# A change to a kernel

A Trainium2 kernel in Tile for eight cores. Each change is traced through the code before it is run; then its result is given, and at the end why.

## The inputs

From the reference program:

~~~python
kernel_name = 'mk_flamingo_gated_d2_seqx_r4_f7f0a2'
~~~

The reference program's inputs, by name, type and shape, before any split over the cores:

~~~text
x: bfloat16 [8, 256, 256]
ctx_1024: bfloat16 [8, 120, 256]
mask_Bx1x1xS2_ff0: bfloat16 [8, 1, 1, 120]
g_xattn: bfloat16 [2]
g_ffn: bfloat16 [2]
L0_xattn_Wq: bfloat16 [256, 256]
L0_xattn_bq: bfloat16 [256]
L0_xattn_Wk: bfloat16 [256, 256]
L0_xattn_bk: bfloat16 [256]
L0_xattn_Wv: bfloat16 [256, 256]
L0_xattn_bv: bfloat16 [256]
L0_xattn_Wo: bfloat16 [256, 256]
L0_xattn_bo: bfloat16 [256]
L0_ffn_router_w: bfloat16 [256, 8]
L0_ffn_w_gate: bfloat16 [8, 256, 688]
L0_ffn_w_up: bfloat16 [8, 256, 688]
L0_ffn_w_down: bfloat16 [8, 688, 256]
L1_xattn_Wq: bfloat16 [256, 256]
L1_xattn_bq: bfloat16 [256]
L1_xattn_Wk: bfloat16 [256, 256]
L1_xattn_bk: bfloat16 [256]
L1_xattn_Wv: bfloat16 [256, 256]
L1_xattn_bv: bfloat16 [256]
L1_xattn_Wo: bfloat16 [256, 256]
L1_xattn_bo: bfloat16 [256]
L1_ffn_router_w: bfloat16 [8, 256]
L1_ffn_w1_all: bfloat16 [8, 256, 256]
L1_ffn_w2_all: bfloat16 [8, 256, 256]
~~~

## The kernel

This version passes the check below.

~~~python
from concourse import bass, mybir
from concourse.libnrt import get_dma_mask_from_physical, logical_to_physical_core_id
from concourse.libnrt import PhysicalAddress
F32 = mybir.dt.float32
BF = mybir.dt.bfloat16
HF = mybir.dt.float16
ACT = mybir.ActivationFunctionType
ALU = mybir.AluOpType
AX = mybir.AxisListType
POOL = mybir.EngineType.Pool
ALL8 = ("core_a", "core_b", "hbm")
P = 128
NK = 120
I0 = 688
HS = 1.0 / 64
PE, DVE, ACTE, POOL_ = "pe", "dve", "act", "pool"
URGENT = (0, 5)
LAT = {"pe": 0.19, "dve": 0.17, "act": 0.16, "pool": 0.17}
class Buf:
    def __init__(self, make=None, ring=None, psum=False, ready=0.0, tile=None):
        self.make, self.ring, self.psum, self.ready, self.tile = make, ring, psum, ready, tile
        self.writer, self.readers, self.users, self.pending = None, [], [], 0
    def __getitem__(self, i):
        if self.tile is None:
            self.tile = self.make()
        return self.tile[i]
class Plan:
    def __init__(self, rings):
        self.ops, self.rings, self.prio = [], rings, 0
    def op(self, eng, dur, fn, r=(), w=()):
        o = dict(eng=eng, dur=dur, fn=fn, prio=(self.prio, len(self.ops)), deps=set(), ready=0.0, new=[], bufs=set())
        for b in r:
            o["ready"] = max(o["ready"], b.ready)
            if b.writer is not None:
                o["deps"].add(b.writer)
            if b.psum:
                o["deps"].update(b.readers)
        for b in w:
            if b.writer is not None:
                o["deps"].add(b.writer)
            elif b.ring and not b.users:
                o["new"].append(b)
            o["deps"].update(b.readers)
        i = len(self.ops)
        o["i"] = i
        for b in r:
            b.readers.append(i)
        for b in w:
            b.writer, b.readers = i, []
        for b in list(r) + list(w):
            if i not in b.users:
                b.users.append(i)
            o["bufs"].add(b)
        o["deps"].discard(i)
        self.ops.append(o)
        return o
    def order(self):
        ops = self.ops
        n = len(ops)
        end = [None] * n
        left = [len(o["deps"]) for o in ops]
        outs = [[] for _ in ops]
        for i, o in enumerate(ops):
            for d in o["deps"]:
                outs[d].append(i)
            for b in o["bufs"]:
                b.pending = len(b.users)
        free = {PE: 0.0, DVE: 0.0, ACTE: 0.0, POOL_: 0.0}
        slots = {k: [0.0] * v for k, v in self.rings.items()}
        rel = {}
        avail = {e: [] for e in free}
        for i, o in enumerate(ops):
            if not left[i]:
                avail[o["eng"]].append(i)
        seq = []
        def ready(i):
            o = ops[i]
            t = o["ready"]
            for d in o["deps"]:
                p = ops[d]
                t = max(t, end[d] + (0.1 if p["eng"] == o["eng"] and p["eng"] != PE else
                                     0.0 if p["eng"] == o["eng"] else LAT[p["eng"]]))
            for b in o["new"]:
                if not slots[b.ring]:
                    return None
                t = max(t, min(slots[b.ring]))
            return t
        while len(seq) < n:
            best = None
            for e, lst in avail.items():
                cand = [(max(t, free[e]), i) for i in lst for t in (ready(i),) if t is not None]
                if not cand:
                    continue
                t0 = min(c[0] for c in cand)
                t, i = min((c for c in cand if c[0] <= t0 + 0.03), key=lambda c: ops[c[1]]["prio"])
                urgent = [c for c in cand if ops[c[1]]["prio"][0] in URGENT and
                          ops[c[1]]["prio"][0] < ops[i]["prio"][0] and c[0] < t0 + 0.8 * ops[i]["dur"]]
                if urgent:
                    t, i = min(urgent)
                if best is None or t < best[0]:
                    best = (t, i)
            assert best is not None, [(i, o["eng"], o["prio"], [b.ring for b in o["new"]]) for e in avail.values() for i in e for o in (ops[i],)]
            t, i = best
            o = ops[i]
            avail[o["eng"]].remove(i)
            for b in o["new"]:
                slots[b.ring].remove(min(slots[b.ring]))
            if o["eng"] == PE and t < 5.3:
                o["dur"] *= 1.65
            end[i] = t + o["dur"]
            o["start"] = t
            free[o["eng"]] = end[i]
            for b in o["bufs"]:
                b.pending -= 1
                rel[b] = max(rel.get(b, 0.0), end[i] + LAT[o["eng"]])
                if b.ring and not b.pending:
                    slots[b.ring].append(rel[b])
            for k in outs[i]:
                left[k] -= 1
                if not left[k]:
                    avail[ops[k]["eng"]].append(k)
            seq.append(i)
        return sorted(seq, key=lambda i: (ops[i]["start"], i))
    def emit(self, warm, windows):
        t = 0.6
        make, windows = windows
        tile, on = None, windows[0][0] is None
        windows = list(windows)
        for i in self.order():
            o = self.ops[i]
            if o["eng"] == PE:
                if windows and i == windows[0][1]["i"]:
                    on, tile = False, None
                    windows.pop(0)
                while t < o["start"] - (0.2 if t > 6.0 else -0.1):
                    if on:
                        if tile is None:
                            tile = make()
                        warm(tile)
                    t += 0.107 if t < 5.2 else 0.068
                t = max(t, o["start"]) + o["dur"]
            o["fn"]()
            if windows and windows[0][0] is not None and i == windows[0][0]["i"]:
                on = True
                t = max(t, o["start"] + o["dur"] + 0.25)
def input_shard_spec():
    return {
        "x": (ALL8, None, None),
        "ctx_1024": (ALL8, None, None),
        "mask_Bx1x1xS2_ff0": (ALL8, None, None, None),
    }
def kernel(tc, ins, outs):
    nc = tc.nc
    V, S, G, T = nc.vector, nc.scalar, nc.gpsimd, nc.tensor
    out = outs[0]
    with (
        tc.sbuf_pool(name="const", bufs=1) as cp,
        tc.sbuf_pool(name="work", bufs=2) as wp,
        tc.psum_pool(name="attn", bufs=3) as ap,
        tc.psum_pool(name="ffn", bufs=4) as fp,
        tc.psum_pool(name="acc", bufs=1) as dp,
    ):
        rings = {"a": 3, "f": 4, "d": 1}
        plan = Plan(rings)
        marks = {"f0": [], "f1": []}
        op = plan.op
        def psum(pool, shape, dt=F32):
            pl = {"a": ap, "f": fp, "d": dp}[pool]
            return Buf(lambda: pl.tile(shape, dt, tag=pool, name="ps_" + pool), ring=pool, psum=True)
        def work(tag, shape, dt, bufs=2):
            rings[tag] = bufs
            return Buf(lambda: wp.tile(shape, dt, tag=tag, name=tag, bufs=bufs), ring=tag)
        def const(name, shape, dt):
            return Buf(tile=cp.tile(shape, dt, name=name))
        clock = {"t": 1.2, "sync": 0.3, "scalar": 0.3, "gpsimd": 0.9}
        def load(buf, sel, src, eng, n):
            getattr(nc, eng).dma_start(sel, src)
            clock[eng] += 0.57
            clock["t"] = max(clock["t"], clock[eng] + (0.9 if eng != "gpsimd" else 0.6)) + max(n / 340e3, 0.02)
            buf.ready = max(buf.ready, clock["t"] + (0.6 if eng != "gpsimd" else 2.3))
        W = {}
        def load_w(key, name, eng):
            W[key] = const(name, [P, 2, 256], BF)
            load(W[key], W[key][:], ins[name][:, :].rearrange("(c p) n -> p c n", p=P), eng, 131072)
        X = const("X", [P, 2, 256], BF)
        load(X, X[:], ins["x"][:, :, :].rearrange("o (t p) d -> p (o t) d", p=P), "sync", 131072)
        ctx = const("ctx", [NK, 256], BF)
        load(ctx, ctx[:], ins["ctx_1024"][0, :, :], "scalar", 61440)
        load_w("k0", "L0_xattn_Wk", "sync")
        load_w("q0", "L0_xattn_Wq", "scalar")
        mhalf = const("mhalf", [P, 1], F32)
        V.memset(mhalf[:], -0.5)
        S.activation(cp.tile([P, 1], F32, name="tbl")[:], mhalf[:], ACT.Tanh)
        ident = const("ident", [P, P], BF)
        V.memset(ident[:], 0.0)
        G.affine_select(out=ident[:], in_=ident[:], compare_op=ALU.not_equal, fill=1.0, base=0,
                        pattern=[[-1, P]], channel_multiplier=1)
        ident.ready = 1.4
        brow = [const(f"brow{l}", [3, 256], BF) for l in range(2)]
        borow = [const(f"borow{l}", [1, 256], BF) for l in range(2)]
        mB = const("mB", [P, NK], BF)
        gin = const("gin", [P, 4], BF)
        RW0 = const("RW0", [P, 2, 8], BF)
        RW1r = const("RW1r", [8, 256], BF)
        def load_bias(l, i, eng):
            load(brow[l], brow[l][i:i + 1, :], ins[f"L{l}_xattn_b{'qkv'[i]}"][:].unsqueeze(0), eng, 512)
        load_bias(0, 1, "gpsimd")
        load_bias(0, 0, "gpsimd")
        load_bias(0, 2, "gpsimd")
        brow[0].ready = 3.6
        load(mB, mB[:], ins["mask_Bx1x1xS2_ff0"][0, 0, 0, :].partition_broadcast(P), "sync", 61440)
        load_w("v0", "L0_xattn_Wv", "scalar")
        load_w("o0", "L0_xattn_Wo", "sync")
        load(gin, gin[:, 0:2], ins["g_xattn"][:].partition_broadcast(P), "scalar", 20000)
        load(gin, gin[:, 2:4], ins["g_ffn"][:].partition_broadcast(P), "scalar", 20000)
        load(borow[0], borow[0][:], ins["L0_xattn_bo"][:].unsqueeze(0), "sync", 512)
        load(RW0, RW0[:], ins["L0_ffn_router_w"][:, :].rearrange("(c p) e -> p c e", p=P), "sync", 37000)
        WG, WU, WD, WD4, WD5 = [], [], [], [], []
        def load_pair(p):
            e = 2 * p
            for lst, w, n in ((WG, "L0_ffn_w_gate", "WG"), (WU, "L0_ffn_w_up", "WU")):
                t = const(f"{n}{p}", [P, 4, I0], BF)
                load(t, t[:], ins[w][e:e + 2, :, :].rearrange("e (k p) n -> p (e k) n", p=P), "sync", 704512)
                lst.append(t)
            wd = ins["L0_ffn_w_down"]
            d = const(f"WD{p}", [P, 2, 4, 256], BF)
            for i in range(2):
                load(d, d[:, i], wd[e + i, 0:512, :].rearrange("(c p) n -> p c n", p=P), "sync", 262144)
            d4 = const(f"WD4{p}", [112, 2, 256], BF)
            load(d4, d4[:], wd[e:e + 2, 512:624, :].rearrange("e p n -> p e n"), "sync", 114688)
            d5 = const(f"WD5{p}", [P, 256], BF)
            for i in range(2):
                load(d5, d5[64 * i:64 * i + 64, :], wd[e + i, 624:688, :], "sync", 32768)
            WD.append(d)
            WD4.append(d4)
            WD5.append(d5)
        for n, k in (("L1_xattn_Wk", "k1"), ("L1_xattn_Wq", "q1"), ("L1_xattn_Wv", "v1"), ("L1_xattn_Wo", "o1")):
            load_w(k, n, "sync")
        for i in range(3):
            load_bias(1, i, "sync")
        load(borow[1], borow[1][:], ins["L1_xattn_bo"][:].unsqueeze(0), "sync", 512)
        load(RW1r, RW1r[:], ins["L1_ffn_router_w"][:, :], "sync", 4096)
        load_pair(0)
        load_pair(1)
        load_pair(2)
        load_pair(3)
        W1 = const("W1", [P, 8, 2, 256], BF)
        W2 = const("W2", [P, 8, 2, 256], BF)
        for e in range(0, 8, 4):
            for wt, n in ((W1, "L1_ffn_w1_all"), (W2, "L1_ffn_w2_all")):
                load(wt, wt[:, e:e + 4].rearrange("p e k n -> p (e k) n"),
                     ins[n][e:e + 4, :, :].rearrange("e (k p) n -> p (e k) n", p=P), "sync", 524288)
        ones = const("ones", [P, P], BF)
        V.memset(ones[:], 1.0)
        dummy = const("dummy", [P, 256], BF)
        V.memset(dummy[:], 0.0)
        KF, KM, VA, WQ, WO, bcol = [None, None], [None, None], [None, None], [None, None], [None, None], [None, None]
        for l in range(2):
            KM[l] = const(f"KM{l}", [P, 2, 2, NK], BF)
            KF[l] = [const(f"KF{l}{j}", [P, 2, 2, P], BF) for j in range(4)]
            for j in range(4):
                if l == 0:
                    V.memset(KF[l][j][:], 0.0)
                else:
                    plan.prio = 2.5
                    op(POOL_, 0.5, lambda j=j: G.memset(KF[1][j][:], 0.0), [Buf(ready=6.0)], [KF[1][j]])
            VA[l] = const(f"VA{l}", [NK, 16, 17], HF)
            V.memset(VA[l][:, :, 16:17], 1.0)
        EV = [cp.tile([P, 7, 256], BF, name=f"EV{t}") for t in range(2)]
        def pe(n, cols):
            return n * (cols * 0.000515 + 0.003)
        def dve(n):
            return 0.067 + n / 960.0
        def dve2(n):
            return 0.067 + n / 1920.0
        def act(n):
            return 0.053 + n / 1200.0
        def pool(n):
            return 0.13 + 0.0019 * n
        def layernorm(x, xb, centre=False):
            st, mv = work("bnst", [P, 6], F32), work("bnmv", [P, 2], F32)
            ve, rs = work("ve", [P, 1], F32), work("rs", [P, 1], F32)
            xn = work("xn", [P, 256], HF)
            op(DVE, 0.335, lambda: V.bn_stats(st[:], x()), [xb], [st])
            op(DVE, 0.075, lambda: V.bn_aggr(mv[:], st[:]), [st], [mv])
            op(DVE, 0.07, lambda: V.tensor_scalar(ve[:], mv[:, 1:2], 1e-5, None, op0=ALU.add), [mv], [ve])
            op(POOL_, 0.505, lambda: G.tensor_tensor(rs[:], ve[:], mhalf[:], op=ALU.pow), [ve, mhalf], [rs])
            if centre:
                op(DVE, 0.323, lambda: V.tensor_scalar(xn[:], x(), mv[:, 0:1], None, op0=ALU.subtract), [xb, mv], [xn])
                return xn, rs
            op(DVE, 0.323, lambda: V.tensor_scalar(xn[:], x(), mv[:, 0:1], rs[:], op0=ALU.subtract, op1=ALU.mult),
               [xb, mv, rs], [xn])
            return xn
        def transposed(xn, pl):
            ps = psum(pl, [P, 2, P], HF)
            xt = work("xT", [P, 2, P], HF, 4)
            def f():
                for c in range(2):
                    T.transpose(ps[:, c, :], xn[:, c * P:(c + 1) * P], identh[:])
            op(PE, pe(2, 128), f, [xn, identh], [ps])
            op(DVE, 0.2, lambda: V.tensor_copy(xt[:], ps[:]), [ps], [xt])
            return xt
        def bias_cols(l):
            tp = psum("f" if l == 0 else "a", [P, 2, 4], BF)
            bcol[l] = const(f"bcol{l}", [P, 2, 3], F32)
            def f():
                for c in range(2):
                    T.transpose(tp[:, c, 0:3], brow[l][:, c * P:(c + 1) * P], ident[0:3, 0:3])
            op(PE, pe(2, 10), f, [brow[l], ident], [tp])
            op(DVE, 0.07, lambda: V.tensor_copy(bcol[l][:], tp[:, :, 0:3]), [tp], [bcol[l]])
        def kv_setup(l, wk, wv):
            kps = psum("a" if l else "f", [P, 2, NK])
            vps = psum("a" if l else "f", [NK, 256])
            def fk():
                for g in range(2):
                    for c in range(2):
                        T.matmul(kps[:, g, :], lhsT=wk[:, c, g * P:(g + 1) * P], rhs=ctxT[:, c, :],
                                 start=c == 0, stop=c == 1)
            def fv():
                for c in range(2):
                    T.matmul(vps[:], lhsT=ctxT[:, c, :], rhs=wv[:, c, :], start=c == 0, stop=c == 1)
            op(PE, pe(4, NK), fk, [wk, ctxT], [kps])
            bm = const(f"bm{l}", [P, 2, 2], F32)
            op(DVE, 0.07, lambda: V.tensor_tensor(bm[:], bcol[l][:, :, 1:2].to_broadcast([P, 2, 2]),
                                                  pm[:].unsqueeze(1).to_broadcast([P, 2, 2]), op=ALU.mult),
               [bcol[l], pm], [bm])
            for g in range(2):
                for par in range(2):
                    if (l == 0 and g and par) or (l and g):
                        op(DVE, 0.31, lambda g=g, par=par: V.tensor_scalar(
                            KM[l][:, g, par, 0:NK], kps[:, g, :], bcol[l][:, g, 1:2], pm[:, par:par + 1],
                            op0=ALU.add, op1=ALU.mult), [kps, bcol[l], pm], [KM[l]])
                        continue
                    op(ACTE, 0.34, lambda g=g, par=par: S.activation(
                        KM[l][:, g, par, 0:NK], kps[:, g, :], ACT.Identity, bias=bm[:, g, par:par + 1],
                        scale=pm[:, par:par + 1]), [kps, bm, pm], [KM[l]])
            for j in range(4):
                r = slice(32 * j, 32 * j + 32)
                op(POOL_, 0.6, lambda r=r, j=j: G.tensor_copy(KF[l][j][r, :, :, 0:NK], KM[l][r]),
                   [KM[l]], [KF[l][j]])
            op(PE, pe(2, 256), fv, [wv, ctxT], [vps])
            op(ACTE, act(256), lambda: S.copy(VA[l][:, :, 0:16], vps[:].rearrange("k (h r) -> k h r", r=16)),
               [vps], [VA[l]])
        last_pt = [None]
        brow_o = [const(f"browo{l}", [1, 256], HF) for l in range(2)]
        def out_bias(l, pl):
            ps = psum(pl, [1, 256])
            bv = const(f"bv{l}", [P, 2], HF)
            op(DVE, 0.07, lambda: V.tensor_copy(bv[:], bcol[l][:, :, 2]), [bcol[l]], [bv])
            def f():
                T.matmul(ps[:], lhsT=ones[0:1, 0:1], rhs=borow[l][:], start=True, stop=False)
                for c in range(2):
                    T.matmul(ps[:], lhsT=bv[:, c:c + 1], rhs=WO[l][:, c, :], start=False, stop=c == 1)
            op(PE, pe(3, 256), f, [ones, borow[l], bv, WO[l]], [ps])
            op(ACTE, act(256), lambda: S.copy(brow_o[l][:], ps[:]), [ps], [brow_o[l]])
        def attention(l, x, xb, xt, name, pl, plq, plst, after=()):
            qps = psum(plq, [P, 2, P])
            qt = work("QT", [P, 2, P], HF)
            def fq():
                for g in range(2):
                    for c in range(2):
                        T.matmul(qps[:, g, :], lhsT=WQ[l][:, c, g * P:(g + 1) * P], rhs=xt[:, c, :],
                                 start=c == 0, stop=c == 1)
            op(PE, pe(4, 128), fq, [WQ[l], xt], [qps])
            op(DVE, dve(256), lambda: V.tensor_tensor(qt[:], qps[:], bcol[l][:, :, 0:1].to_broadcast([P, 2, P]),
                                                      op=ALU.add), [qps, bcol[l]], [qt])
            nmx, pt = [], []
            sall = [psum(pl, [P, 4, NK]) for j in range(4)]
            def fm(js):
                for j in js:
                    T.matmul(sall[j][:].rearrange("p a k -> p (a k)"), lhsT=ones[:],
                             rhs=mneg[:].rearrange("p a k -> p (a k)"), start=True, stop=False)
            if l == 0:
                for j in range(4):
                    op(PE, pe(1, 480), lambda j=j: fm((j,)), [mneg, ones] + ([] if pl == "a" else [xt, qt, *after]), [sall[j]])
            for j in range(4):
                sps = sall[j]
                nm = work(f"nmx{j}", [P, 4], BF)
                def fs(j=j, sps=sps):
                    r = slice(32 * j, 32 * j + 32)
                    for g in range(2):
                        T.matmul(sps[:, 2 * g:2 * g + 2, :], lhsT=qt[r, g, :], rhs=KM[l][r, g, :, 0:NK],
                                 start=l == 1, stop=l == 1 or g == 1)
                op(PE, pe(2, 80), fs, [qt, KM[l]], [sps])
                op(DVE, 0.565, lambda nm=nm, sps=sps: V.tensor_reduce(out=nm[:], in_=sps[:], axis=AX.X, op=ALU.max,
                                                                      negate=True), [sps], [nm])
                nmx.append(nm)
            early = plst != pl
            st = [psum(plst, [P, 4, P]) for j in range(4)]
            def fkq(j, start, stop):
                for a in range(4):
                    T.matmul(st[j][:, a, :], lhsT=KF[l][j][:, a // 2, a % 2, :], rhs=qt[:, a // 2, :],
                             start=start and a == 0, stop=stop and a == 3)
            def fnm(j, start, stop):
                for a in range(4):
                    T.matmul(st[j][:, a, :], lhsT=nmx[j][:, a:a + 1].to_broadcast([P, P]), rhs=ident[:],
                             start=start and a == 0, stop=stop and a == 3)
            for j in range(4):
                sps = st[j]
                if early:
                    op(PE, pe(4, 128), lambda j=j: fkq(j, True, False), [KF[l][j], qt, *after], [st[j]])
                    op(PE, pe(4, 128), lambda j=j: fnm(j, False, True), [nmx[j], ident], [sps])
                else:
                    op(PE, pe(8, 128), lambda j=j: (fnm(j, True, False), fkq(j, False, True)),
                       [nmx[j], ident, KF[l][j], qt], [sps])
                p_ = work(f"PT{j}", [NK, 4, P], HF)
                def fe(sps=sps, p_=p_):
                    if l == 0:
                        S.activation(p_[:], sps[0:NK, :, :], ACT.Exp, scale=0.25, bias=mcol[0:NK, :])
                    else:
                        S.activation(p_[:], sps[0:NK, :, :], ACT.Exp, scale=0.25)
                op(ACTE, act(512) + (0.093 if l == 0 else 0), fe, [sps] + ([mcol] if l == 0 else []), [p_])
                pt.append(p_)
                last_pt[0] = p_
            ops = psum(pl, [P, 16, 17])
            for j in range(4):
                def fo(j=j):
                    for a in range(4):
                        h = 8 * (a // 2) + 2 * j + a % 2
                        T.matmul(ops[:, h, :], lhsT=pt[j][:, a, :], rhs=VA[l][:, h, :], start=True, stop=True)
                op(PE, 0.11, fo, [pt[j], VA[l]], [ops])
            rec = work("rec", [P, 16, 1], F32)
            on = work("on", [P, 16, 16], HF)
            op(DVE, 0.17, lambda: V.reciprocal(rec[:], ops[:, :, 16:17]), [ops], [rec])
            op(DVE, dve(256), lambda: V.tensor_tensor(on[:], ops[:, :, 0:16], rec[:].to_broadcast([P, 16, 16]),
                                                      op=ALU.mult), [ops, rec], [on])
            tps = psum(pl, [P, 2, P], HF)
            ot = work("OT", [P, 2, P], HF)
            def ft():
                onf = on[:].rearrange("p h r -> p (h r)")
                for c in range(2):
                    T.transpose(tps[:, c, :], onf[:, c * P:(c + 1) * P], identh[:])
            op(PE, pe(2, 128), ft, [on, identh], [tps])
            op(DVE, 0.2, lambda: V.tensor_copy(ot[:], tps[:]), [tps], [ot])
            aps = psum(pl, [P, 256])
            op(PE, pe(1, 256), lambda: T.matmul(aps[:], lhsT=ones[0:1, :], rhs=brow_o[l][:], start=True, stop=False),
               [ones, brow_o[l], on], [aps])
            def fa():
                for c in range(2):
                    T.matmul(aps[:], lhsT=ot[:, c, :], rhs=WO[l][:, c, :], start=False, stop=c == 1)
            op(PE, pe(2, 256), fa, [ot, WO[l]], [aps])
            x1 = const(f"x1_{name}", [P, 256], F32)
            op(DVE, 0.4, lambda: V.scalar_tensor_tensor(out=x1[:], in0=aps[:], scalar=tg[:, l:l + 1], in1=x(),
                                                        op0=ALU.mult, op1=ALU.add), [aps, tg, xb], [x1])
            return x1
        def router(l, xt, rw, pl, inv=None, groups=((0, 4, True), (4, 8, True))):
            lps = psum(pl, [P, 8])
            mx, nm = work("mx", [P, 8], F32), work("nm", [P, 1], F32)
            e, z = work("e", [P, 8], F32), work("z", [P, 1], F32)
            em, s2 = work("em", [P, 8], F32), work("s2", [P, 1], F32)
            rs, c = work("rr", [P, 1], F32), work("c", [P, 8], HF)
            def fl():
                for k in range(2):
                    T.matmul(lps[:], lhsT=xt[:, k, :], rhs=rw[:, k, :], start=k == 0, stop=k == 1)
            op(PE, 0.06, fl, [xt, rw], [lps])
            op(DVE, 0.073, lambda: V.max(mx[:], lps[:]), [lps], [mx])
            if inv is None:
                op(DVE, 0.07, lambda: V.tensor_scalar(nm[:], mx[:, 0:1], -1.0, None, op0=ALU.mult), [mx], [nm])
                op(ACTE, 0.2, lambda: S.activation(e[:], lps[:], ACT.Exp, bias=nm[:], accum_out=z[:]),
                   [lps, nm], [e, z])
            else:
                op(DVE, 0.07, lambda: V.tensor_scalar(nm[:], mx[:, 0:1], inv[:], -1.0, op0=ALU.mult, op1=ALU.mult),
                   [mx, inv], [nm])
                op(ACTE, 0.2, lambda: S.activation(e[:], lps[:], ACT.Exp, bias=nm[:], scale=inv[:]),
                   [lps, nm, inv], [e, z])
            op(DVE, 0.135, lambda: V.scalar_tensor_tensor(out=em[:], in0=lps[:], scalar=mx[:, 1:2], in1=e[:],
                                                          op0=ALU.is_ge, op1=ALU.mult, accum_out=s2[:]),
               [lps, mx, e], [em, s2])
            if l == 0:
                op(DVE, 0.07, lambda: V.scalar_tensor_tensor(out=s2[:], in0=z[:], scalar=1e-6, in1=s2[:],
                                                             op0=ALU.mult, op1=ALU.add), [z, s2], [s2])
            op(DVE, 0.08, lambda: V.reciprocal(rs[:], s2[:]), [s2], [rs])
            op(DVE, 0.13, lambda: V.tensor_scalar(c[:], em[:], rs[:], None, op0=ALU.mult), [em, rs], [c])
            cB = {}
            for lo, hi, copy in groups:
                n = hi - lo
                ps = psum(pl, [P, n, P])
                def fb(lo=lo, n=n, ps=ps):
                    for i in range(n):
                        T.matmul(ps[:, i, :], lhsT=c[:, lo + i:lo + i + 1].to_broadcast([P, P]), rhs=identh[:],
                                 start=True, stop=True)
                op(PE, pe(n, 128), fb, [c, identh], [ps])
                t = ps
                if copy:
                    t = work(f"cB{lo}_{n}", [P, n, P], HF)
                    op(ACTE, act(n * P), lambda t=t, ps=ps: S.copy(t[:], ps[:]), [ps], [t])
                for e_ in range(lo, hi):
                    cB[e_] = t, e_ - lo, copy
            return cB
        def scaled_x(xt, cB, e):
            xe = work("xe", [P, 2, P], HF, 6)
            t, k, _ = cB[e]
            op(POOL_, 0.625, lambda: G.tensor_tensor(xe[:], xt[:], t[:, k:k + 1, :].to_broadcast([P, 2, P]),
                                                     op=ALU.mult), [xt, t], [xe])
            return xe
        GP, UP = [None] * 4, [None] * 4
        def proj_op(ps, i, w, wb, xb):
            def f():
                for k in range(2):
                    T.matmul(ps[:, i, :], lhsT=w(k), rhs=xb[:, k, :], start=k == 0, stop=k == 1)
            op(PE, pe(2, 128), f, [wb, xb], [ps])
        def ffn0(half, xt, cB, x1, dst):
            acc = psum("d", [P, 256])
            first = [True]
            def down(hb, h, wb, w, last=False):
                def f(first=first[0]):
                    T.matmul(acc[:], lhsT=h(), rhs=w, start=first, stop=last)
                first[0] = False
                o = op(PE, pe(1, 256), f, [hb, wb], [acc])
                marks["f0"].append(o)
            for p in range(4):
                wg, wu = WG[p], WU[p]
                if GP[p] is None:
                    for lst, w, n in ((GP, wg, "G"), (UP, wu, "U")):
                        t = const(f"{n}P{p}", [P, 2, 2, 64], BF)
                        op(DVE, 0.135, lambda t=t, w=w: V.tensor_copy(
                            t[:], w[:, :, 624:688].rearrange("p (e k) n -> p k e n", k=2)), [w], [t])
                        lst[p] = t
                hs = []
                late = half == 0 and p == 0
                xes = [xt if late else scaled_x(xt, cB, 2 * p + i) for i in range(2)]
                for i in range(2):
                    gps, ups = psum("f", [P, 4, P]), psum("f", [P, 4, P])
                    for a in range(4):
                        proj_op(gps, a, lambda k, i=i, a=a, wg=wg: wg[:, 2 * i + k, a * P:a * P + P], wg, xt)
                    t, a_ = work("tnh", [P, 4, P], F32), work("sg", [P, 4, P], HF)
                    uc, h = work("uc", [P, 4, P], HF), work(f"h{half}", [P, 4, P], HF, 4)
                    op(ACTE, act(512), lambda t=t, g=gps: S.activation(t[:], g[:], ACT.Tanh, scale=0.5), [gps], [t])
                    op(DVE, dve(512), lambda t=t, g=gps, a_=a_: V.scalar_tensor_tensor(
                        out=a_[:], in0=t[:], scalar=1.0, in1=g[:], op0=ALU.add, op1=ALU.mult), [t, gps], [a_])
                    for a in range(4):
                        proj_op(ups, a, lambda k, i=i, a=a, wu=wu: wu[:, 2 * i + k, a * P:a * P + P], wu, xes[i])
                    op(ACTE, act(512), lambda uc=uc, u=ups: S.activation(uc[:], u[:], ACT.Copy, scale=HS / 2),
                       [ups], [uc])
                    if i == 0:
                        op(POOL_, 1.12, lambda h=h, a_=a_, uc=uc: G.tensor_tensor(h[:], a_[:], uc[:], op=ALU.mult),
                           [a_, uc], [h])
                    else:
                        op(DVE, dve2(512), lambda h=h, a_=a_, uc=uc: V.tensor_tensor(h[:], a_[:], uc[:], op=ALU.mult),
                           [a_, uc], [h])
                    if late:
                        h0, h = h, work(f"h{half}", [P, 4, P], HF, 4)
                        t = cB[0][0]
                        op(DVE, dve2(512), lambda h=h, h0=h0, t=t, i=i: V.tensor_tensor(
                            h[:], h0[:], t[:, i:i + 1, :].to_broadcast([P, 4, P]), op=ALU.mult), [h0, t], [h])
                    hs.append(h)
                gps, ups = psum("f", [P, 3, P]), psum("f", [P, 3, P])
                for i in range(2):
                    proj_op(gps, i, lambda k, i=i, wg=wg: wg[:, 2 * i + k, 512:640], wg, xt)
                proj_op(gps, 2, lambda k, p=p: GP[p][:, k].rearrange("p e n -> p (e n)"), GP[p], xt)
                for i in range(2):
                    proj_op(ups, i, lambda k, i=i, wu=wu: wu[:, 2 * i + k, 512:640], wu, xes[i])
                proj_op(ups, 2, lambda k, p=p: UP[p][:, k].rearrange("p e n -> p (e n)"), UP[p], xt)
                t, a_ = work("tnh3", [P, 3, P], F32), work("sg3", [P, 3, P], HF)
                uc, w5 = work("uc3", [P, 2, P], HF), work("w5", [P, P], HF)
                h4, h5 = work(f"h4{half}", [P, 2, P], HF), work(f"h5{half}", [P, P], HF)
                op(ACTE, act(384), lambda t=t, g=gps: S.activation(t[:], g[:], ACT.Tanh, scale=0.5), [gps], [t])
                op(DVE, dve(384), lambda t=t, g=gps, a_=a_: V.scalar_tensor_tensor(
                    out=a_[:], in0=t[:], scalar=1.0, in1=g[:], op0=ALU.add, op1=ALU.mult), [t, gps], [a_])
                op(ACTE, act(256), lambda uc=uc, u=ups: S.activation(uc[:], u[:, 0:2, :], ACT.Copy, scale=HS / 2),
                   [ups], [uc])
                def f5(w5=w5, ups=ups, p=p):
                    for i in range(2):
                        r = slice(64 * i, 64 * i + 64)
                        e = 2 * p + i
                        V.scalar_tensor_tensor(out=w5[r], in0=ups[r, 2, :], scalar=HS / 2, in1=cB[e][0][r, cB[e][1], :],
                                               op0=ALU.mult, op1=ALU.mult)
                op(DVE, 0.4, f5, [ups, cB[2 * p][0]], [w5])
                op(DVE, dve2(256), lambda h4=h4, a_=a_, uc=uc: V.tensor_tensor(h4[:], a_[:, 0:2, :], uc[:], op=ALU.mult),
                   [a_, uc], [h4])
                op(DVE, dve2(128), lambda h5=h5, a_=a_, w5=w5: V.tensor_tensor(h5[:], a_[:, 2, :], w5[:], op=ALU.mult),
                   [a_, w5], [h5])
                if late:
                    g4, h4 = h4, work(f"h4{half}", [P, 2, P], HF)
                    op(DVE, dve2(256), lambda h4=h4, g4=g4, t=cB[0][0]: V.tensor_tensor(
                        h4[:], g4[:], t[:, 0:2, :], op=ALU.mult), [g4, cB[0][0]], [h4])
                for i in range(2):
                    for k in range(4):
                        down(hs[i], lambda h=hs[i], k=k: h[:, k, :], WD[p], WD[p][:, i, k, :])
                for i in range(2):
                    down(h4, lambda h4=h4, i=i: h4[0:112, i, :], WD4[p], WD4[p][:, i, :])
                down(h5, lambda h5=h5: h5[:], WD5[p], WD5[p][:], last=p == 3)
            op(DVE, 0.4, lambda: V.scalar_tensor_tensor(out=dst[:], in0=acc[:], scalar=tgs[:, 2:3], in1=x1[:],
                                                        op0=ALU.mult, op1=ALU.add), [acc, tgs, x1], [dst])
        def ffn1(half, xt, cB, x3, scale, dst, dstv):
            acc = psum("d", [P, 256])
            prio = plan.prio
            for e in range(8):
                ps = psum("f", [P, 2, P])
                r, h0 = work("relu", [P, 2, P], HF, 5), work(f"hq{half}", [P, 2, P], BF, 8)
                h = work(f"hr{half}", [P, 2, P], BF, 4)
                t, k_, fast = cB[e]
                for i in range(2):
                    plan.prio = prio - 0.4
                    proj_op(ps, i, lambda k, e=e, i=i: W1[:, e, k, i * P:(i + 1) * P], W1, xt)
                plan.prio = prio
                op(ACTE, act(256), lambda r=r, ps=ps: S.activation(r[:], ps[:], ACT.Relu, scale=0.125), [ps], [r])
                if e in (1, 4, 6):
                    op(POOL_, 0.625, lambda r=r, h0=h0: G.tensor_tensor(h0[:], r[:], r[:], op=ALU.mult), [r], [h0])
                else:
                    op(DVE, dve2(256), lambda r=r, h0=h0: V.tensor_tensor(h0[:], r[:], r[:], op=ALU.mult), [r], [h0])
                op(DVE, (dve2 if fast else dve)(256), lambda h=h, h0=h0, t=t, k_=k_: V.tensor_tensor(
                    h[:], h0[:], t[:, k_:k_ + 1, :].to_broadcast([P, 2, P]), op=ALU.mult), [h0, t], [h])
                def f(e=e, h=h):
                    for i in range(2):
                        T.matmul(acc[:], lhsT=h[:, i, :], rhs=W2[:, e, i, :], start=e == 0 and i == 0,
                                 stop=e == 7 and i == 1)
                o = op(PE, pe(2, 256), f, [h, W2], [acc])
                if e == 0:
                    marks["f1"].append(o)
            o = op(DVE, 0.4, lambda: V.scalar_tensor_tensor(out=dstv(), in0=acc[:], scalar=scale[:], in1=x3[:],
                                                        op0=ALU.mult, op1=ALU.add), [acc, scale, x3], [dst])
            marks["f1"].append(o)
        identh = const("identh", [P, P], HF)
        pm = const("pm", [P, 2], F32)
        mneg = const("mneg", [P, 4, NK], BF)
        mcol = const("mcol", [NK, 1], F32)
        tg, tgs = const("tg", [P, 4], F32), const("tgs", [P, 4], F32)
        ctxT = const("ctxT", [P, 2, NK], BF)
        WQ[0], WO[0] = W["q0"], W["o0"]
        plan.prio = 1
        op(DVE, 0.1, lambda: V.tensor_copy(identh[:], ident[:]), [ident], [identh])
        op(DVE, 0.2, lambda: V.tensor_reduce(out=pm[:], in_=ident[:].rearrange("p (j t r) -> p t j r", t=2, r=16),
                                             axis=AX.XY, op=ALU.add), [ident], [pm])
        plan.prio = 0
        xn0 = layernorm(lambda: X[:, 0, :], X)
        plan.prio = 1
        tp = psum("f", [P, 2, NK], BF)
        def fct():
            for c in range(2):
                T.transpose(tp[:, c, :], ctx[:, c * P:(c + 1) * P], ident[0:NK, 0:NK])
        op(PE, pe(2, NK), fct, [ctx, ident], [tp])
        op(DVE, 0.19, lambda: V.tensor_copy(ctxT[:], tp[:]), [tp], [ctxT])
        bias_cols(0)
        op(DVE, 0.2, lambda: V.tensor_scalar(mneg[:], mB[:].unsqueeze(1).to_broadcast([P, 4, NK]), -4.0e9 / P, None,
                                             op0=ALU.mult), [mB], [mneg])
        kv_setup(0, W["k0"], W["v0"])
        mps = psum("f", [NK, 1])
        op(PE, 0.03, lambda: T.matmul(mps[:], lhsT=mneg[0:1, 0, :], rhs=ones[0:1, 0:1], start=True, stop=True),
           [mneg, ones], [mps])
        op(DVE, 0.07, lambda: V.tensor_scalar(mcol[:], mps[:], 0.25 * P, None, op0=ALU.mult), [mps], [mcol])
        plan.prio = 1.5
        out_bias(0, "f")
        plan.prio = 2
        op(ACTE, 0.1, lambda: S.activation(tg[:], gin[:], ACT.Tanh), [gin], [tg])
        op(DVE, 0.07, lambda: V.tensor_scalar(tgs[:], tg[:], 1.0 / HS, None, op0=ALU.mult), [tg], [tgs])
        plan.prio = 9
        for t in range(2):
            op(POOL_, 1.53, lambda t=t: G.memset(EV[t][:], 0.0), [Buf(ready=9.0 + 2 * t)], [])
        x1, x2, x3, xT1, cBs = [None] * 2, [None] * 2, [None] * 2, [None] * 2, [None] * 2
        for t in range(2):
            plan.prio = 0 if t == 0 else 2
            pl = "f" if t else "a"
            xn = layernorm(lambda: X[:, 1, :], X) if t else xn0
            x1[t] = attention(0, lambda t=t: X[:, t, :], X, transposed(xn, "f"), f"0{t}", pl, "f", "f",
                          [last_pt[0]] if t else ())
            xT1[t] = transposed(layernorm(lambda t=t: x1[t][:], x1[t]), pl)
            cBs[t] = router(0, xT1[t], RW0, pl)
        def setup1():
            bias_cols(1)
            def wtrans(key, eng):
                src = W[key]
                dst = const("wT" + key, [P, 2, 256], BF)
                ps = psum("a", [P, 2, 2, P], BF)
                def f():
                    for c in range(2):
                        for r in range(2):
                            T.transpose(ps[:, c, r, :], src[:, r, c * P:(c + 1) * P], ident[:])
                op(PE, pe(4, 128), f, [src, ident], [ps])
                if eng == DVE:
                    op(DVE, 0.33, lambda: V.tensor_copy(dst[:], ps[:].rearrange("p c r n -> p c (r n)")), [ps], [dst])
                else:
                    op(ACTE, act(512), lambda: S.copy(dst[:], ps[:].rearrange("p c r n -> p c (r n)")), [ps], [dst])
                return dst
            wk = wtrans("k1", DVE)
            wv = wtrans("v1", ACTE)
            kv_setup(1, wk, wv)
            WQ[1] = wtrans("q1", ACTE)
            WO[1] = wtrans("o1", DVE)
            out_bias(1, "a")
            rw = const("RW1", [P, 2, 8], BF)
            ps = psum("a", [P, 2, 8], BF)
            def f():
                for c in range(2):
                    T.transpose(ps[:, c, :], RW1r[:, c * P:(c + 1) * P], ident[0:8, 0:8])
            op(PE, 0.06, f, [RW1r, ident], [ps])
            op(DVE, 0.07, lambda: V.tensor_copy(rw[:], ps[:]), [ps], [rw])
            return rw
        OUT = cp.tile([P, 2, 256], BF, name="OUT")
        OB = [Buf(), Buf()]
        f1, scl = [None, None], [None, None]
        for t in range(2):
            x2[t] = const(f"x2_{t}", [P, 256], F32)
        plan.prio = 4
        ffn0(0, xT1[0], cBs[0], x1[0], x2[0])
        plan.prio = 3
        RW1 = setup1()
        for t in range(2):
            if t == 1:
                plan.prio = 6
                ffn0(1, xT1[1], cBs[1], x1[1], x2[1])
            plan.prio = 5 if t else 3
            xt = transposed(layernorm(lambda t=t: x2[t][:], x2[t]), "a")
            x3[t] = attention(1, lambda t=t: x2[t][:], x2[t], xt, f"1{t}", "a", "a", "f" if t else "a")
            plan.prio = 5 if t else 6.5
            xc, inv = layernorm(lambda t=t: x3[t][:], x3[t], True)
            xt = transposed(xc, "a")
            f1[t] = xt, router(1, xt, RW1, "a", inv, *([((0, 2, False), (2, 5, True), (5, 8, True))] if t else []))
            scl[t] = const(f"scl{t}", [P, 1], F32)
            op(DVE, 0.07, lambda inv=inv, t=t: V.tensor_scalar(
                scl[t][:], inv[:], inv[:], tgs[:, 3:4], op0=ALU.mult, op1=ALU.mult), [inv, tgs], [scl[t]])
        for t in range(2):
            plan.prio = 7 + t
            ffn1(t, *f1[t], x3[t], scl[t], OB[t], lambda t=t: OUT[:, t, :])
        E = mybir.EngineType
        with tc.manual_schedule(engines={E.PE, E.DVE, E.Activation, E.Pool}):
            plan.emit(lambda t: T.matmul(t[:, 0:P], lhsT=dummy[:, 0:P], rhs=dummy[:, 0:P], start=True, stop=True),
                      (lambda: psum("d", [P, 256]), [(None, marks["f0"][0]), (marks["f1"][1], marks["f1"][2])]))
        ov = out[:, :, :].rearrange("b (t p) d -> p b t d", p=P)
        with tc.collective(replica_groups=[list(range(8))], shared_outs=[EV[0][:], EV[1][:]], sems=2) as cc:
            for t in range(2):
                nc.sync.dma_start(ov[:, 0, t, :], OUT[:, t, :])
                for arm in tc.SwitchCoreId([POOL], n=128):
                    me = arm.logical % 8
                    base = arm.logical - me
                    def phys(r):
                        return logical_to_physical_core_id(base + r, arm.node_id_4)
                    if me:
                        pa = PhysicalAddress.from_phys(phys(0), node_id=arm.node_id_4)
                        cc.remote_dma(EV[t][:, me - 1, :], OUT[:, t, :], remote_sem=cc.sems[t], pid=pa.pnc,
                                      routing_id=pa.rid,
                                      dma_engine_mask=get_dma_mask_from_physical(arm.pa.phys, phys(0)))
                    else:
                        n = sum(bin(get_dma_mask_from_physical(phys(r), phys(0))).count("1") for r in range(1, 8))
                        if t == 0:
                            cc.wait_entry_barrier(synchronizes=[EV[0][:], EV[1][:]])
                        cc.wait_inc(cc.sems[t], n, acquire=[EV[t][:]])
                nc.sync.dma_start(ov[:, 1:8, t, :], EV[t][:])
~~~

## The check

Each version is built for the chip and then run in the instruction-level simulator with its race detector on. The run must end, and the outputs must be finite and agree with the reference within bounds. A version can fail by a data race, a semaphore race, a deadlock, NaN or inf, wrong values, a read of memory that it has not written, or a refusal by the build. The simulator fills memory that was never written with NaN and refuses most reads of bytes that still belong to an earlier tile. Tile gives a tile its slot at its first write; tiles of one tag take their slots in the order in which the code first writes them, while other ready work may be reordered; a deadlock over slots is found when the kernel is built.

## Change 1, to the kernel above

~~~diff
--- before.py
+++ after.py
@@ -386,6 +386,7 @@
                                                                       negate=True), [sps], [nm])
                 nmx.append(nm)
             early = plst != pl
+            rows = not early
             st = [psum(plst, [P, 4, P]) for j in range(4)]
             def fkq(j, start, stop):
                 for a in range(4):
@@ -395,9 +396,20 @@
                 for a in range(4):
                     T.matmul(st[j][:, a, :], lhsT=nmx[j][:, a:a + 1].to_broadcast([P, P]), rhs=ident[:],
                              start=start and a == 0, stop=stop and a == 3)
+            if rows:
+                def ft4(q):
+                    for j in range(4):
+                        T.matmul(st[q][:, j, :], lhsT=nmx[j][:, q:q + 1].to_broadcast([P, P]), rhs=ident[:],
+                                 start=j == 0, stop=False)
+                    for j in range(4):
+                        r = slice(32 * j, 32 * j + 32)
+                        T.matmul(st[q][0:NK, j, :], lhsT=KM[l][r, q // 2, q % 2, :], rhs=qt[r, q // 2, :],
+                                 start=False, stop=j == 3)
             for j in range(4):
                 sps = st[j]
-                if early:
+                if rows:
+                    op(PE, 0.37, lambda j=j: ft4(j), [*nmx, ident, KM[l], qt], [sps])
+                elif early:
                     op(PE, pe(4, 128), lambda j=j: fkq(j, True, False), [KF[l][j], qt, *after], [st[j]])
                     op(PE, pe(4, 128), lambda j=j: fnm(j, False, True), [nmx[j], ident], [sps])
                 else:
@@ -416,7 +428,7 @@
             for j in range(4):
                 def fo(j=j):
                     for a in range(4):
-                        h = 8 * (a // 2) + 2 * j + a % 2
+                        h = 8 * (j // 2) + 2 * a + j % 2 if rows else 8 * (a // 2) + 2 * j + a % 2
                         T.matmul(ops[:, h, :], lhsT=pt[j][:, a, :], rhs=VA[l][:, h, :], start=True, stop=True)
                 op(PE, 0.11, fo, [pt[j], VA[l]], [ops])
             rec = work("rec", [P, 16, 1], F32)
~~~

### Trace

1. The diff, hunk by hunk.
 - Hunk 1 adds `rows = not early`, a flag per `attention` call.
 - Hunk 2 adds `ft4(q)`. It fills `st[q]` (`[P, 4, P]` F32, 2048 bytes per partition) with four K=128 matmuls from `nmx` and `ident`, then four K=32 matmuls from `KM[l][r, ...]` and `qt[r, ...]` into `st[q][0:NK, j, :]`. It also adds a `rows` branch whose op reads `[*nmx, ident, KM[l], qt]` and writes `sps`.
 - Hunk 3 alters the head index `h` in `fo`, which picks the slice of `ops` and of `VA[l]`.

2. Which calls take the branch? `early = plst != pl`.
 - Layer 0, t=0 passes pl "a", plst "f", so `rows` is False.
 - Layer 0, t=1 passes "f" and "f", so `rows` is True.
 - Layer 1, t=0 passes "a" and "a": True.
 - Layer 1, t=1 passes "a" and "f": False.

 The new code therefore runs twice per core, four `ft4` ops each time.

3. Does the head numbering hold? The score tile `sps[:, 2 * g:2 * g + 2, :]` has index 2g+par, from row group j, so column q of `nmx[j]` belongs to head 8·(q//2)+2j+q%2.
 - For q=0, j=0 both parts of `st[0][:, 0, :]` are head 0. For q=1, j=2 the head is 0+4+1=5. For q=3, j=3 it is 8+6+1=15.
 - In `fo` the outer `j` is now q and `a` is the row group: `8 * (j // 2) + 2 * a + j % 2` gives 0, 5 and 15 for the same trips.
 - The conditional expression binds looser than the sums, so the old formula survives whole for `rows` False. The sixteen heads are each written once. The index is consistent.

4. Is K=32 on `KM` equal to K=128 on `KF`? `G.tensor_copy(KF[l][j][r, :, :, 0:NK], KM[l][r])` copies rows 32j to 32j+31, and all other rows of `KF` are memset to zero. The product is therefore the same over the 120 keys. Partitions 120 to 127 receive only the negated maximum, and `S.activation(p_[:], sps[0:NK, :, :]` does not read them. No value is lost.

5. Are the accumulation flags right within the bank? The first matmul, j=0, has `start=j == 0` True and covers 128 partitions, clearing the bits of the bank over all four quadrants. The trips j=1, 2, 3 find clear bits and overwrite columns 128–255, 256–383 and 384–511. The K=32 matmuls have `start=False` and find set bits, so they add. `stop` comes on the last one. If the eight ran strictly one after another, the sum would be score minus maximum.

6. Are slots and order safe in the plan? The op names every `nmx[j]`, so `st[0]` is first written after all four reductions.
 - In layer 1, t=0, ring "a" has 3 slots and `sall` has 4 tiles. `sall[3]` takes the slot that `sall[0]` frees after its reduce. No `st` tile takes a slot before the reductions are planned, since its op is not in `avail` until `left` is zero. `st[3]` then waits for the `Exp` of an earlier `st`, which needs only that earlier tile.
 - In layer 0, t=1, ring "f" has 4 slots, and the same argument holds.
 - `nmx{j}` has two buffers per tag, and all readers are registered. No cycle appears.

7. Are the operands legal? `lhsT=KM[l][r, q // 2, q % 2, :]` is `[32, 120]` BF, `rhs=qt[r, q // 2, :]` is `[32, 128]` HF, and both start at partition 32j in SBUF. `fs` already pairs these two buffers at the same partitions, with the roles swapped. M=120 fits 128 columns, the output starts at PSUM partition 0, and 128 F32 columns stay inside one 2 KiB bank. `KM` is written by the `ACTE` and `DVE` ops of `kv_setup` and `qt` by the DVE add, both named in the read list. Nothing here would be refused.

8. Can the four K=32 matmuls of one `ft4` meet in one bank? Take q=0.
 - j=0 uses operands on partitions 0–31, row tile 0, and writes `st[0][0:120, 0, :]`.
 - j=1 uses partitions 32–63, row tile 32, and writes `st[0][0:120, 1, :]`.
 - j=2 uses row tile 64, and j=3 uses row tile 96.

 All four outputs lie in the same 2 KiB bank and in the same four quadrants. Only the columns differ. The tensor engine page of the Trainium skill states that matmuls in distinct row groups run concurrently, starting about 4 ns apart. Each streams N=128 columns, so their PSUM writes overlap. Starting and completing in program order does not separate them.

9. Does anything order those writes? The loop `for j in range(4): ... T.matmul(st[q][0:NK, j, :], ...)` issues them back to back on one queue inside a single `fn`, with no instruction of another engine and no wait between them. Tile gives two TensorE instructions queue order only, which is not enough between row tiles. The PSUM page of the Trainium skill says that different row tiles cannot access one PSUM bank at the same time, that software must synchronise them, and that two such writes of one tiling mode into one bank and quadrant raise a collision.

10. Does the code elsewhere do the same, which would weaken step 9? In `fs`, `sps=sall[j]` and `r` depend on the same j, so each row tile writes its own tile: row tile 0 into `sall[0]`, row tile 32 into `sall[1]`. Its two trips over `g` share one row tile. `fkq` and `fnm` use all 128 rows, so the matmuls of that path occupy every row group. The new loop is the first place where K=32 matmuls of different row groups write one tile. The full-array matmuls ahead of the loop in `ft4` use all row groups, so the conflict lies only among the four K=32 ones.

11. Other places. `fo` still writes `ops[:, h, :]` with contraction over 120 partitions, one row tile, and `start=True` per slice; nothing accumulates there. `KF` keeps its readers in the early calls. The `warm` matmuls write a tile of tag "d" with K=128.

12. Weighing. The arithmetic, head order, slots and operand rules all close. The remaining fault is in `ft4`: for every q, in layer 0 t=1 and layer 1 t=0, four different row tiles write one PSUM bank without ordering. It does not depend on schedule, since the four are adjacent on the queue. Layer 0, t=1 should meet it first. The expected failure is a PSUM bank conflict reported as a race; a pass would require the check not to see row-tile overlap.

Verdict before the run: it fails with a data race (chance of passing: 10 in 100).

### Result

The version failed with a data race.

~~~text
concourse.bass_interp.WorkerRaceCondition: Worker process crashed during simulation: 1 (exit code 1), 2 (exit code 1), 3 (exit code 1), 4 (exit code 1), 5 (exit code 1), 6 (exit code 1), 7 (exit code 1), 8 (exit code 1)
Worker 1 raised bass_rust.PsumBankConflict: PSUM bank conflict (core 0): PE WRITE(ps_f_633) and the earlier PE WRITE(ps_f_633) both use PSUM bank 6, partitions 0-31, and nothing orders them: the earlier instruction is PE instruction #408 and engine PE is only synchronized with PE instructions through #358. PSUM collision: two Tensor Engine matmuls from different row tiles (stationary operands at SBUF partitions 0 and 32, tiling mode 32x128) write the same PSUM bank quadrant (partitions 0-119 and 0-119) without ordering. The PE array runs different row tiles of one tiling mode concurrently; on  [cut]
Prior Instruction I-638 :  PE Matmult out=[dt.float32@ps_f_633_set:[[512, 120], [1, 128]]] in=[dt.float16@QT_488_set:[[256, 32], [1, 128]], dt.bfloat16@KM0_217_set:[[480, 32], [1, 120]]] start_tensor_calc=False stop_tensor_calc=False tile_size=(32, 128) tile_position=(0, 0) ldweights=False  layer=timed_kernel
Current Instruction I-639 :  PE Matmult out=[dt.float32@ps_f_633_set+128:[[512, 120], [1, 128]]] in=[dt.float16@QT_488_set+8192:[[256, 32], [1, 128]], dt.bfloat16@KM0_217_set+15360:[[480, 32], [1, 120]]] start_tensor_calc=False stop_tensor_calc=False tile_size=(32, 128) tile_position=(32, 0) ldweights=False  layer=timed_kernel
Prior Instruction Traceback:
File "kernel.py", line 729, in kernel
plan.emit(lambda t: T.matmul(t[:, 0:P], lhsT=dummy[:, 0:P], rhs=dummy[:, 0:P], start=True, stop=True),
File "kernel.py", line 142, in emit
o["fn"]()
File "kernel.py", line 411, in <lambda>
op(PE, 0.37, lambda j=j: ft4(j), [*nmx, ident, KM[l], qt], [sps])
E
~~~

## Why change 1 failed

Another version passed the same check. Against the failing version:

~~~diff
--- before.py
+++ after.py
@@ -386,7 +386,8 @@
                                                                       negate=True), [sps], [nm])
                 nmx.append(nm)
             early = plst != pl
-            rows = not early
+            if name == "10":
+                plan.prio = 5.5
             st = [psum(plst, [P, 4, P]) for j in range(4)]
             def fkq(j, start, stop):
                 for a in range(4):
@@ -396,20 +397,9 @@
                 for a in range(4):
                     T.matmul(st[j][:, a, :], lhsT=nmx[j][:, a:a + 1].to_broadcast([P, P]), rhs=ident[:],
                              start=start and a == 0, stop=stop and a == 3)
-            if rows:
-                def ft4(q):
-                    for j in range(4):
-                        T.matmul(st[q][:, j, :], lhsT=nmx[j][:, q:q + 1].to_broadcast([P, P]), rhs=ident[:],
-                                 start=j == 0, stop=False)
-                    for j in range(4):
-                        r = slice(32 * j, 32 * j + 32)
-                        T.matmul(st[q][0:NK, j, :], lhsT=KM[l][r, q // 2, q % 2, :], rhs=qt[r, q // 2, :],
-                                 start=False, stop=j == 3)
             for j in range(4):
                 sps = st[j]
-                if rows:
-                    op(PE, 0.37, lambda j=j: ft4(j), [*nmx, ident, KM[l], qt], [sps])
-                elif early:
+                if early:
                     op(PE, pe(4, 128), lambda j=j: fkq(j, True, False), [KF[l][j], qt, *after], [st[j]])
                     op(PE, pe(4, 128), lambda j=j: fnm(j, False, True), [nmx[j], ident], [sps])
                 else:
@@ -428,7 +418,7 @@
             for j in range(4):
                 def fo(j=j):
                     for a in range(4):
-                        h = 8 * (j // 2) + 2 * a + j % 2 if rows else 8 * (a // 2) + 2 * j + a % 2
+                        h = 8 * (a // 2) + 2 * j + a % 2
                         T.matmul(ops[:, h, :], lhsT=pt[j][:, a, :], rhs=VA[l][:, h, :], start=True, stop=True)
                 op(PE, 0.11, fo, [pt[j], VA[l]], [ops])
             rec = work("rec", [P, 16, 1], F32)
~~~

In `ft4(q)` the second loop issues four K=32 matmuls back to back: `T.matmul(st[q][0:NK, j, :], lhsT=KM[l][r, q // 2, q % 2, :], rhs=qt[r, q // 2, :]` with `r = slice(32 * j, 32 * j + 32)`. The row tile follows j, but the bank follows q, so four different row tiles write the one 2 KiB bank of `st[q]`, in the same quadrants, at disjoint columns.

The message names the pair j=0 and j=1: I-638 at tile position (0, 0) and I-639 at (32, 0), the second at +128, both on `ps_f_633` in PSUM bank 6. The tag "f" with `ft4` points to the layer 0, t=1 call. PE is synchronised with itself only through #358, and the earlier write is #408.

The rule is in the PSUM page and in the message: different row tiles of one tiling mode run concurrently, and software must order their writes to one bank and quadrant.

The repair deletes `ft4` and its branch and returns to `fkq`, whose `KF` operand spans all 128 rows, with zeros outside its 32. That is a cure. The repair also restores the old `h` and sets `plan.prio = 5.5` for the call named "10"; neither line bears on the fault. `fs` also uses 32-row tiles, but each j writes its own `sall[j]`, which protects it.

The fault would be met on a chip too: the page measured error 1004 at four or more columns per matmul, and here there are 128.

The trace in hindsight. The forecast was right. Steps 8 and 9 decided it, with row tiles 0 and 32 writing the same bank, and step 12 named layer 0, t=1, which the tag `ps_f` supports.

In step 6, "No `st` tile takes a slot before the reductions are planned" holds for both calls. In layer 1 the four `fs` ops read the same buffers at the same `prio`, so `order` picks them by index and `sall[3]` is the last of the four to get a slot. Which slot it then takes is not tested by this result.

The result settles that the check sees row-tile overlap, left open in step 12. It does not test the head numbering or the flags of steps 3 to 5 (not run).

To carry over. When a change splits a K=128 matmul into 32-row pieces, check for each pair of these pieces whether the row tile changes while the PSUM bank and quadrant stay the same; queue order and disjoint columns do not separate them.
